# A change to a kernel

A Trainium2 kernel in raw Bass. Each change is traced through the code before it is run; then its result is given, and at the end why.

## The inputs

From the reference program:

~~~python
kernel_name = 'mk_adaln_d1_jaxref_r8_41a9a2'
_drawn_inputs = setup_inputs
def setup_inputs(seed: int=0):
    np.random.seed(seed)
    _w = jnp.asarray
    def _L0_attn_setup():
        import jax, jax.numpy as jnp
        import numpy as np
        NUM_HEADS = 16
        key = jax.random.key(seed)
        k1, k2, k3 = jax.random.split(key, 3)
        B, S, H = (2, 256, 256)
        x = jax.random.normal(k1, (B, S, H), dtype=jnp.float32)
        lim_qkv = (6.0 / (H + 3 * H)) ** 0.5
        lim_out = (6.0 / (H + H)) ** 0.5
        Wqkv = jax.random.uniform(k2, (3 * H, H), jnp.float32, -lim_qkv, lim_qkv)
        bqkv = jnp.zeros((3 * H,), jnp.float32)
        Wout = jax.random.uniform(k3, (H, H), jnp.float32, -lim_out, lim_out)
        bout = jnp.zeros((H,), jnp.float32)
        return {'x': x, 'Wqkv': Wqkv, 'bqkv': bqkv, 'Wout': Wout, 'bout': bout}
    _L0_attn_in = _L0_attn_setup()
    def _L0_ffn_setup():
        import jax, jax.numpy as jnp
        import numpy as np
        E, H, I = (8, 256, 512)
        TOP_K = 1
        B, S = (1, 256)
        key = jax.random.key(seed)
        ks = jax.random.split(key, 7)
        std = 0.02
        return {'hidden_states': jax.random.normal(ks[0], (B, S, H), dtype=jnp.float32), 'router_w': jax.random.normal(ks[1], (E, H), dtype=jnp.float32) * std, 'gate_up_proj': jax.random.normal(ks[2], (E, H, 2 * I), dtype=jnp.float32) * std, 'down_proj': jax.random.normal(ks[3], (E, I, H), dtype=jnp.float32) * std, 'shared_gate_w': jax.random.normal(ks[4], (H, I), dtype=jnp.float32) * std, 'shared_up_w': jax.random.normal(ks[5], (H, I), dtype=jnp.float32) * std, 'shared_down_w': jax.random.normal(ks[6], (I, H), dtype=jnp.float32) * std}
    _L0_ffn_in = _L0_ffn_setup()
    _L0_c = _w((lambda *s: np.random.randn(*s).astype(np.float32) * 0.05)(4, 256))
    _L0_wmod = _w((lambda *s: np.random.randn(*s).astype(np.float32) * 0.05)(256, 6 * 256) * 256 ** (-0.5))
    _d = {'L0_attn_x': _L0_attn_in['x'], 'L0_attn_Wqkv': _L0_attn_in['Wqkv'], 'L0_attn_bqkv': _L0_attn_in['bqkv'], 'L0_attn_Wout': _L0_attn_in['Wout'], 'L0_attn_bout': _L0_attn_in['bout'], 'L0_ffn_router_w': _L0_ffn_in['router_w'], 'L0_ffn_gate_up_proj': _L0_ffn_in['gate_up_proj'], 'L0_ffn_down_proj': _L0_ffn_in['down_proj'], 'L0_ffn_shared_gate_w': _L0_ffn_in['shared_gate_w'], 'L0_ffn_shared_up_w': _L0_ffn_in['shared_up_w'], 'L0_ffn_shared_down_w': _L0_ffn_in['shared_down_w'], 'L0_c': _L0_c, 'L0_wmod': _L0_wmod}
    _x0 = _d['L0_attn_x']
    _d['L0_attn_x'] = jax.random.normal(jax.random.fold_in(jax.random.key(seed), 1), (4, 512, 256), dtype=_x0.dtype)
    del _x0
    return _d
def setup_inputs(seed=0):
    import zlib
    import numpy as np
    out = dict(_drawn_inputs(seed))
    spreads = {'L0_attn_bqkv': (0.0, 0.309), 'L0_attn_bout': (0.0, 0.332)}
    factors = {'L0_ffn_router_w': 8.0,
     'L0_ffn_gate_up_proj': 8.0,
     'L0_ffn_down_proj': 8.0,
     'L0_ffn_shared_gate_w': 8.0,
     'L0_ffn_shared_up_w': 8.0,
     'L0_ffn_shared_down_w': 8.0}
    for name, (base, spread) in spreads.items():
        noise = np.random.default_rng([zlib.crc32(name.encode()), seed]).standard_normal(out[name].shape)
        drawn = base * np.exp(spread * noise) if base else spread * noise
        out[name] = jnp.asarray(drawn.astype(out[name].dtype))
    for name, factor in factors.items():
        out[name] = (out[name] * factor).astype(out[name].dtype)
    return out
~~~

## The kernel

This version passes the check below. Parts that the changes do not touch are left out, as marked.

~~~python
import numpy as np
import concourse.bass as bass
from concourse import mybir
from contextlib import ExitStack
F32, F16, BF16, I32 = mybir.dt.float32, mybir.dt.float16, mybir.dt.bfloat16, mybir.dt.int32
U32 = mybir.dt.uint32
ALU = mybir.AluOpType
ACT = mybir.ActivationFunctionType
AX = mybir.AxisListType
P = 128
B, S, H = 4, 512, 256
NH, HD = 16, 16
E, I = 8, 512
TT = S // P
NT = B * TT
KC = H // P
FC = I // P
RT = NT + E - 1
WS = 64.0
EPS = 1e-5
WE = KC * 2 * I + FC * H
WX = 2 * WE
OOB = 1 << 20
NEG = -1e30
UNITS = 11
BU = 4 * UNITS
CUM = [4, 8, 10, 11]
STEP = 1024
RG = 8
# ... lines 30 to 38 stand in the diff
def place(e):
    return (E - e) * WX + (GAP if E - e >= NEAR else 0)
# ... lines 41 to 44 left out
SIDE = [(1, "max", 0, 1), (4, "v", 1, 0), (5, "stats1", 2, 0), (6, "v", 1, 1),
        (9, "attn", -1, 0), (10, "norm1", 2, 0), (11, "attn", -1, 1),
        (14, "turn", 2, 0), (16, "turn", 2, 1), (19, "out", -1, 0), (21, "out", -1, 1),
        (22, "stats2", -1, 0), (23, "qk", 2, 0), (25, "scale2", -1, 0), (25, "qk", 2, 1), (26, "max", 1, 0),
        (27, "scale2", -1, 1), (29, "scale2", -1, 2), (29, "qk", 2, 2),
        (31, "scale2", -1, 3), (31, "qk", 2, 3),
        (20, "bias", 0, 0), (37, "h2", -1, 0), (39, "h2", -1, 1),
        (42, "route", -1, 0), (2, "expo", -2, 0), (4, "score", -2, 0), (6, "rows", -2, 0), (8, "rows", -2, 1)]
# ... lines 53 to 58 stand in the diff
            if at - (min(early, at - 2) if d == 2 else 0) == n and 0 <= b + d < B]
    if b == B - 1:
        jobs += [(job, c, part) for at, job, c, part in LAST if at == n]
    return jobs
def build(nc, x, wqkvT, bqkv, bqkc, woutT, bout, rwT, gup, down, sgw, suw, sdw, cT, wmod, out):
    ctx = ExitStack()
    with ctx:
        def sb(name, shape, dt=F32):
            return ctx.enter_context(nc.sbuf_tensor(name, shape, dt))
        def sem(name):
            return ctx.enter_context(nc.semaphore(name))
# ... lines 70 to 75 stand in the diff
        rowg = sb("rowg", [P, RG, 2 * H])
# ... lines 77 to 82 stand in the diff
        ffn = W[:, NEAR * WX:NEAR * WX + GAP].bitcast(F32)
        probs = W[:, (E + 1) * WX:(E + 1) * WX + GAP].bitcast(F32)
# ... lines 85 to 99 left out
        it = sb("it", [P, RT])
# ... lines 101 to 114 left out
        mv2 = sb("mv2", [P, NT, 2])
        ve2 = sb("ve2", [P, NT])
        rs2 = sb("rs2", [P, NT])
# ... lines 118 to 124 left out
        top = sb("top", [P, NT])
# ... lines 126 to 149 left out
        srow = sb("srow", [P, NT])
# ... lines 151 to 164 left out
        for _ in range(2):
# ... lines 166 to 172 left out
        bc = early(2 * 3 * H).rearrange("p (r n) -> p r n", r=2)
# ... lines 174 to 240 left out
        s_pv = sem("s_pv")
# ... lines 242 to 247 left out
        s_o = sem("s_o")
        s_x2 = sem("s_x2")
        s_mv2 = sem("s_mv2")
        s_rstd2 = sem("s_rstd2")
        s_hm = sem("s_hm")
        s_h2 = sem("s_h2")
        s_h2v = sem("s_h2v")
        s_expo = sem("s_expo")
        s_rows = sem("s_rows")
        s_rows3 = sem("s_rows3")
        s_h2w = sem("s_h2w")
# ... lines 259 to 261 left out
        s_htd = sem("s_htd")
        s_r = sem("s_r")
# ... lines 264 to 273 stand in the diff
        s_hid = sem("s_hid")
        s_hh = sem("s_hh")
# ... lines 276 to 284 left out
        s_top = sem("s_top")
        s_sg = sem("s_sg")
# ... lines 287 to 312 left out
        def released(job, c, k):
            return {"down": (s_ye, TT * c + 2 * (k + 1)),
                    "max": (s_neg, 2 * c + k + 1), "v": (s_v, TT * c + 2 * (k + 1)),
                    "attn": (s_atl, KC * c + k + 1), "turn": (s_h32, KC * c + k + 1),
# ... lines 317 to 349 stand in the diff
        @block.sync
        def _(sp):
            sp.dma_start(x_sb[:, 0:TT, :], x[0].rearrange("(t p) n -> p t n", p=P)).then_inc(s_x[0], 16)
# ... lines 353 to 388 left out
            def mod_rows(b):
                r = b % 2
                if b >= 2:
                    sp.wait_ge(s_h2, TT * (b - 1))
                sp.dma_start(bc[:, r, :], mod_d[b, 0:3 * H].partition_broadcast(P)).then_inc(s_bc[r], 16)
# ... lines 394 to 396 left out
            def maxima(b, f):
                r = b % 2
                sp.wait_ge(s_ngw, 16 * (2 * b + f + 1))
# ... lines 400 to 415 stand in the diff
                    sp.dma_start(dst[:, I:2 * I], suw[u * P:(u + 1) * P, :]).then_inc(s, 16)
                elif e == E:
                    sp.dma_start(dst, sdw.rearrange("(f p) n -> p f n", p=P)).then_inc(s, 32)
                elif u < 2:
# ... lines 420 to 437 stand in the diff
                    maxima(b, 1)
                if b == 0:
                    sp.wait_ge(s_gbb, 16)
# ... lines 441 to 449 stand in the diff
                    qk_out(1, 0)
# ... lines 451 to 460 left out
                    mod_rows(b + 1)
# ... lines 462 to 467 stand in the diff
                    mod_rows(0)
                    sp.dma_start(gbb[:, :, :], mod_d[:, 3 * H:4 * H].partition_broadcast(P)).then_inc(s_gbb, 16)
            def result(b):
                sp.wait_ge(s_x3, TT * (b + 1))
                sp.dma_start(out[b].rearrange("(t p) n -> p t n", p=P),
# ... lines 473 to 484 stand in the diff
        def _(po):
            g = nc.gpsimd
            n_po = [0]
            def link(ins):
                n_po[0] += 1
                ins.then_inc(s_po, 1)
                po.wait_ge(s_po, n_po[0])
# ... lines 492 to 557 left out
            def bias_x(b):
                po.wait_ge(s_bc[b % 2], 16 * (b // 2 + 1))
                po.wait_ge(s_xn, TT * (b + 1))
                if b == 0:
                    po.wait_ge(s_bias, 48)
# ... lines 563 to 567 left out
            def mask(G, j):
                po.wait_ge(s_exp, UNITS * G + CUM[j])
                d = PT[j][:, :, 0:P]
# ... lines 571 to 577 stand in the diff
                n = TT * b + t
                po.wait_ge(s_srow, b + 1)
# ... lines 580 to 589 stand in the diff
            for u in range(4):
                qk_low(0, u)
            constants()
            for b in range(-1, B):
                for n in range(BU):
                    if b < 0 and n in (14, 26):
# ... lines 596 to 605 stand in the diff
                        elif job == "turn":
# ... lines 607 to 615 left out
                        elif job == "rows":
                            rows(c, 2 * k)
# ... lines 618 to 630 stand in the diff
                g.indirect_dma_start(rowg[:, r % RG, :], None, h2_d,
                                     bass.IndirectOffsetOnAxis(ap=gidx[:, r:r + 1].bitcast(U32), axis=0)
                                     ).then_inc(s_gr[r % RG], 16)
# ... lines 634 to 644 stand in the diff
            for r in range(RT):
                po.wait_ge(s_rye, r + 1)
                g.indirect_dma_start(out.rearrange("b s n -> (b s) n"),
                                     bass.IndirectOffsetOnAxis(ap=sidx[:, r:r + 1].bitcast(U32), axis=0),
                                     ry[r % YR], None, bounds_check=B * S - 1, oob_is_err=False,
                                     compute_op=ALU.add).then_inc(s_add[r % YR], 16)
                if r + RG < RT:
                    gather(r + RG)
            for k in range(YR):
                po.wait_ge(s_add[k], 16 * sum(r % YR == k for r in range(RT)))
        @block.scalar
        def _(ac):
# ... lines 657 to 665 left out
            def h_parts(b, k):
# ... lines 667 to 672 left out
                for dst, s in ((h1[:, 0, k], s_h1h), (h32[:, k], s_h32)):
                    a.activation(dst, side_bank("turn", b, k)[:, :], ACT.Identity, bias=sac[:, k, b:b + 1],
                                 scale=cac[:, k, b:b + 1]).then_inc(s, 1)
            def qk_parts(b, u):
# ... lines 677 to 684 left out
                for dst, s in ((qk16[:, 2 * isk, u // 2], s_qh), (q32[:, u % 2], s_q32)):
                    a.activation(dst, side_bank("qk", b, u)[:, :], ACT.Identity,
                                 bias=bqk[:, 2 * isk + u // 2:2 * isk + u // 2 + 1],
                                 scale=1.0 / WS if isk else 0.25 / WS).then_inc(s, 1)
# ... lines 689 to 703 left out
            def attn_high(b, k):
                ac.wait_ge(s_at, KC * b + k + 1)
                if b and k == 0:
                    ac.wait_ge(s_o, TT * b)
                a.activation(aT[:, 0, k], side_bank("attn", b, k)[:, :], ACT.Copy).then_inc(s_ath, 1)
            def h2_high(b, k):
                ac.wait_ge(s_ht, 2 * b + k + 1)
                a.activation(h2T[:, 0, k, S * b:S * (b + 1)], side_bank("h2", b, k)[:, :], ACT.Copy).then_inc(s_hta, 1)
            def expo(b):
                ac.wait_ge(s_top, b + 1)
                a.activation(ex[:, TT * b:TT * (b + 1)], top[:, TT * b:TT * (b + 1)], ACT.Exp,
                             scale=-1.0).then_inc(s_expo, 1)
            def rows(b):
                ac.wait_ge(s_h2w, 16 * b)
# ... lines 718 to 739 stand in the diff
                    ac.wait_ge(s_pv, 16 * (B - 1))
                if n >= 2:
                    ac.wait_ge(s_hid, n - 1)
                deep = n < FC * DEEP
                a.activation(g32[:, n % 2], up_banks(n)[0][:, :], ACT.Tanh if deep else ACT.Silu,
                             scale=0.5 / WS if deep else 1.0 / WS).then_inc(s_silu, 1)
            def hidden_high(n):
                ac.wait_ge(s_hid, n + 1)
                if n >= FC and n % FC == 0:
                    ac.wait_ge(s_y, TT * (n // FC))
                a.activation(hT[:, 0, n % FC], hid[:, n % 2], ACT.Copy).then_inc(s_hh, 1)
# ... lines 751 to 759 left out
            for b in range(-1, B):
                for n in range(BU):
                    G = NG * b + n // UNITS
# ... lines 763 to 766 left out
                    for job, c, k in side_jobs(b, n):
# ... lines 768 to 773 left out
                        elif job == "h2":
                            h2_high(c, k)
                        elif job == "expo":
                            expo(c)
                        elif job == "up":
# ... lines 779 to 809 stand in the diff
                    ac.wait_ge(s_ry, r - 1)
                a.activation(rhT[:, r % 2, 0].rearrange("p f n -> p (f n)"), T1[:, :],
                             ACT.Copy).then_inc(s_rhh, 1)
            def rows_in_high(r):
# ... lines 814 to 816 left out
                a.activation(xT[r % 2][:, 0:H], T0[:, 0:H], ACT.Copy).then_inc(s_rxh, 1)
# ... lines 818 to 829 left out
        def _(ve):
            v = nc.vector
            n_dv = [0]
            def link(ins):
                n_dv[0] += 1
                ins.then_inc(s_dv, 1)
                ve.wait_ge(s_dv, n_dv[0])
# ... lines 837 to 853 left out
            def v_out(b, k):
# ... lines 855 to 859 left out
                for t in (2 * k, 2 * k + 1):
                    dst = v1[b % 2][:, NH * 17 * t:NH * 17 * (t + 1)].rearrange("p (h d) -> p h d", d=17)
# ... lines 862 to 899 left out
            def normalise(G):
                b, gr = G // NG, G % NG
# ... lines 902 to 908 left out
                dst = an.rearrange("p t (h two d) -> p two t h d", two=2, d=HD)[:, par, :, hp0:hp0 + 4]
                v.tensor_tensor(dst, src[:, :, :, 0:HD], r.unsqueeze(3).to_broadcast([P, TT, 4, HD]),
                                ALU.mult).then_inc(s_nrm, 1)
            def attn_low(b, k):
                ve.wait_ge(s_ath, KC * b + k + 1)
                if b and k == 0:
                    ve.wait_ge(s_o, TT * b)
                v.tensor_tensor(aT[:, 1, k], side_bank("attn", b, k)[:, :], aT[:, 0, k],
                                ALU.subtract).then_inc(s_atl, 1)
            def residual(b, k):
# ... lines 919 to 930 left out
            def stats2(b):
                ve.wait_ge(s_x2, TT * (b + 1))
                for t in range(TT):
                    i = v.bn_stats(st2[:, TT * b + t], x_sb[:, TT * b + t])
                link(i)
                for t in range(TT):
                    i = v.bn_aggr(mv2[:, TT * b + t], st2[:, TT * b + t])
                i.then_inc(s_mv2, 1)
            def scale2(b, t):
                n = TT * b + t
                ve.wait_ge(s_mv2, b + 1)
# ... lines 942 to 951 stand in the diff
                                h2T[:, 0, k, S * b:S * (b + 1)], ALU.subtract).then_inc(s_htd, 1)
            def logits(b):
                ve.wait_ge(s_r, b + 1)
                v.tensor_scalar(lg[:, TT * b:TT * (b + 1), :],
                                side_bank("route", b, 0)[:, 0:TT * E].rearrange("p (t e) -> p t e", t=TT),
                                1.0 / WS, None, ALU.mult).then_inc(s_lg, 1)
                ve.wait_ge(s_lg, b + 1)
                v.tensor_reduce(top[:, TT * b:TT * (b + 1)], lg[:, TT * b:TT * (b + 1), :], AX.X,
                                ALU.max).then_inc(s_top, 1)
            def score(b):
                ve.wait_ge(s_expo, b + 1)
# ... lines 963 to 973 stand in the diff
                ve.wait_ge(s_u, n + 1)
# ... lines 975 to 977 left out
                scale = 1.0 / WS
                if n < FC * DEEP:
                    scale = 0.5 / WS ** 2
                    link(v.scalar_tensor_tensor(g32[:, n % 2], g32[:, n % 2], 1.0, up_banks(n)[0][:, :],
                                                ALU.add, ALU.mult))
                v.scalar_tensor_tensor(hid[:, n % 2], up_banks(n)[1][:, :], scale, g32[:, n % 2],
                                       ALU.mult, ALU.mult).then_inc(s_hid, 1)
            def hidden_low(n):
                ve.wait_ge(s_hh, n + 1)
                ve.wait_ge(s_hid, n + 1)
                if n >= FC and n % FC == 0:
                    ve.wait_ge(s_y, TT * (n // FC))
                v.tensor_tensor(hT[:, 1, n % FC], hid[:, n % 2], hT[:, 0, n % FC], ALU.subtract).then_inc(s_hl, 1)
# ... lines 991 to 993 left out
            def shared_out(b, half):
# ... lines 995 to 1019 left out
            for b in range(-1, B):
                for n in range(BU):
                    G = NG * b + n // UNITS
# ... lines 1023 to 1028 left out
                    for job, c, k in side_jobs(b, n):
# ... lines 1030 to 1049 left out
                        elif job == "route":
                            logits(c)
                        elif job == "up":
                            hidden(FC * c + k)
                        elif job == "hidden":
# ... lines 1055 to 1063 stand in the diff
                ve.wait_ge(s_top, B)
                ve.wait_ge(s_const, 5)
                link(v.tensor_tensor(oh[:, :, :], lg[:, :, :], top[:, :].unsqueeze(2).to_broadcast([P, NT, E]),
# ... lines 1067 to 1073 left out
            def slots():
# ... lines 1075 to 1080 left out
                link(v.tensor_tensor_scan(ends[:, :], onesE[:, :], ntile[:, :], 0.0, ALU.mult, ALU.add))
                link(v.tensor_tensor(base[:, :], ends[:, :], ntile[:, :], ALU.subtract))
                link(v.tensor_scalar(base[:, :], base[:, :], float(P), None, ALU.mult))
                link(v.tensor_tensor(posf[:, :, :], rank, base[:, :].unsqueeze(1).to_broadcast([P, NT, E]),
# ... lines 1085 to 1090 stand in the diff
                link(v.tensor_tensor(poslo[:, :], posr[:, :], poshi[:, :], ALU.subtract))
                link(v.tensor_tensor(ohh[:, :, :], itp[:, :].unsqueeze(1).to_broadcast([P, NT, RT]),
                                     poshi[:, :].unsqueeze(2).to_broadcast([P, NT, RT]), ALU.is_equal))
                v.tensor_tensor(ohv[:, :, :], ohh[:, :, :], idp[:, :].unsqueeze(2).to_broadcast([P, NT, RT]),
                                ALU.mult).then_inc(s_pos, 1)
# ... lines 1096 to 1099 left out
            def experts():
                link(v.tensor_tensor(tec[:, :, :], it[:, :].unsqueeze(2).to_broadcast([P, RT, E]),
                                     ends[:, :].unsqueeze(1).to_broadcast([P, RT, E]), ALU.is_ge))
                link(v.tensor_reduce(tef[:, :], tec[:, :, :], AX.X, ALU.add))
                link(v.tensor_scalar(teg[:, :], tef[:, :], E - NEAR + 0.5, float(GAP), ALU.is_lt, ALU.mult))
                link(v.tensor_scalar(tef[:, :], tef[:, :], -float(WX), float(E * WX), ALU.mult, ALU.add))
                v.tensor_tensor(te_i[:, :], tef[:, :], teg[:, :], ALU.add).then_inc(s_te, 1)
            def places():
                ve.wait_ge(s_inv, 1)
                inv = T1[:, H:H + RT]
# ... lines 1110 to 1151 stand in the diff
            def routed_low(r):
                ve.wait_ge(s_rhh, r + 1)
                v.tensor_tensor(rhT[:, r % 2, 1].rearrange("p f n -> p (f n)"), T1[:, :],
                                rhT[:, r % 2, 0].rearrange("p f n -> p (f n)"), ALU.subtract).then_inc(s_rhl, 1)
            def routed_out(r):
# ... lines 1157 to 1159 left out
                v.scalar_tensor_tensor(ry[r % YR], [T2, OTb][r % 2][:, 0:H], 1.0 / WS, rowg[:, r % RG, H:2 * H],
                                       ALU.mult, ALU.mult).then_inc(s_rye, 1)
# ... lines 1162 to 1180 left out
        def _(pe):
# ... lines 1182 to 1251 left out
            def scores_t(N):
# ... lines 1253 to 1260 left out
                before = [n for n in range(max(N - 3, 0), N) if t_bank(n) is t_bank(N)]
# ... lines 1262 to 1271 left out
            def values(G, j):
                b, gr = G // NG, G % NG
# ... lines 1274 to 1293 left out
            def attn_turn(b, k):
                pe.wait_ge(s_nrm, NG * (b + 1))
                if b == B - 1:
                    pe.wait_ge(s_exp, BU * B)
                for t in range(TT):
                    q = t_.transpose(side_bank("attn", b, k)[:, P * t:P * (t + 1)],
                                     an[:, t, P * k:P * (k + 1)], ident[:, :])
                q.then_inc(s_at, 1)
            def output(b, half):
                pe.wait_ge(s_atl, KC * (b + 1))
                if b == 0:
                    pe.wait_ge(s_wl, 2)
                for t in (2 * half, 2 * half + 1):
                    sl = slice(P * t, P * (t + 1))
                    split_mm(side_bank("out", b, half)[:, H * (t % 2):H * (t % 2 + 1)],
                             [(aT[:, 0, k, sl], aT[:, 1, k, sl], wo16[:, 0, k], wo16[:, 1, k])
                              for k in range(KC)]).then_inc(s_o, 1)
            def h2_turn(b, k):
# ... lines 1312 to 1319 stand in the diff
                q.then_inc(s_ht, 1)
            def router(b):
                pe.wait_ge(s_htd, KC * (b + 1))
                for t in range(TT):
                    sl = slice(S * b + P * t, S * b + P * (t + 1))
                    q = split_mm(side_bank("route", b, 0)[:, E * t:E * (t + 1)],
                                 [(h2T[:, 0, k, sl], h2T[:, 1, k, sl], rw16[:, 0, k], rw16[:, 1, k])
                                  for k in range(KC)])
                q.then_inc(s_r, 1)
            def we(e, part, k_or_f, lo, n, is_down=False):
                c = place(e) + part * WE + (KC * 2 * I + H * k_or_f if is_down else 2 * I * k_or_f) + lo
                return W[:, c:c + n]
            def shared_up(n):
                b, f = n // FC, n % FC
# ... lines 1334 to 1340 stand in the diff
                else:
                    pe.wait_ge(s_hid, n - 1)
                if n == FC * DEEP + 1:
# ... lines 1344 to 1349 left out
            def shared_down(b, half):
                pe.wait_ge(s_hl, FC * (b + 1))
                if b == DEEP:
                    pe.wait_ge(s_x2, TT * (B - 1) + 2 * (half + 1))
                elif b > DEEP:
                    pe.wait_ge(s_ye, TT * (b - 1) + 2 * (half + 1))
                for t in (2 * half, 2 * half + 1):
                    y = (M1 if b < DEEP else [T2, OTb][half])[:, H * (t % 2):H * (t % 2 + 1)]
                    sl = slice(P * t, P * (t + 1))
                    split_mm(y, [(hT[:, 0, f, sl], hT[:, 1, f, sl], we(E, 0, f, 0, H, True),
                                  we(E, 1, f, 0, H, True)) for f in range(FC)]).then_inc(s_y, 1)
# ... lines 1361 to 1369 left out
            for b in range(-1, B):
                for n in range(BU):
                    G = NG * b + n // UNITS
# ... lines 1373 to 1412 left out
            def ranks():
# ... lines 1414 to 1426 left out
            def inverse():
                pe.wait_ge(s_pos, 1)
                for t in range(NT):
                    if t % 4 == 0:
                        pe.wait_ge(s_ohl, t // 4 + 1)
                    q = t_.matmul(T1[:, H:H + RT], ohl[:, t], ohv[:, t], start=(t == 0), stop=(t == NT - 1))
                q.then_inc(s_inv, 1)
            def rows_turn(r):
                pe.wait_ge(s_gr[r % RG], 16 * (r // RG + 1))
                if r:
                    pe.wait_ge(s_rxe, r)
# ... lines 1438 to 1466 stand in the diff
                    c = 2 * I * k + half
                    pairs.append((xT[r % 2][:, P * k:P * (k + 1)], xT[r % 2][:, H + P * k:H + P * (k + 1)],
                                  W[:, bass.ds(off + c, I)], W[:, bass.ds(off + (c + WE), I)]))
# ... lines 1470 to 1479 left out
            def down_rows(r, off):
# ... lines 1481 to 1486 left out
                for f in range(FC):
                    c = KC * 2 * I + H * f
                    pairs.append((rhT[:, r % 2, 0, f], rhT[:, r % 2, 1, f],
# ... lines 1490 to 1497 stand in the diff
                    hidden_turn(r - 1)
                if r < RT:
                    offs[r] = t_.value_load(te_i[0:1, r:r + 1], min_val=0, max_val=E * WX + GAP)
# ... lines 1501 to 1537 left out
~~~

## The check

Each version is built for the chip and then run in the instruction-level simulator with its race detector on. The run must end, and the outputs must be finite and agree with the reference within bounds. A version can fail by a data race, a semaphore race, a deadlock, NaN or inf, wrong values, a read of memory that it has not written, or a refusal by the build. The simulator fills memory that was never written with NaN and refuses most reads of bytes that still belong to an earlier tile.

## Change 1, to the kernel above

~~~diff
--- before.py
+++ after.py
@@ -30,9 +30,10 @@
 YR = 4
 NEAR = 3
 GAP = 10240
-SPLIT_AT = 5
 DEEP = 1
-POOL_UNITS = (9, 11, 13, 15, 17, 19, 21, 23, 25)
+DIRECT = 9
+BOUNCED = 3 * (E + 1) - DIRECT
+POOL_LOW = (0, 1, 2, 4, 6, 9, 10, 12, 14, 15, 17)
 NG = 4
 def group_heads(g):
     return g % 2, 4 * (g // 2)
@@ -53,6 +54,11 @@
 LAST = [(3, "up", 0, 0), (7, "hidden", 0, 0), (8, "up", 0, 1), (12, "hidden", 0, 1), (13, "up", 0, 2),
         (17, "hidden", 0, 2), (18, "up", 0, 3), (24, "hidden", 0, 3), (28, "down", 0, 0),
         (31, "down", 0, 1)]
+SPLITS = {-1: {20: 0, 30: 1, 36: 2},
+          0: {2: 3, 7: 4, 12: 5, 17: 6, 21: 7},
+          1: {2: 8, 7: 9, 12: 10, 17: 11, 21: 12},
+          2: {2: 13, 7: 14, 12: 15, 17: 16, 21: 17, 28: 18, 33: 19, 38: 20},
+          3: {5: 21, 8: 22, 14: 23, 17: 24, 23: 25, 27: 26}}
 def side_jobs(b, n):
     early = 6 if b < 0 else 0
     jobs = [(job, b + d, part) for at, job, d, part in SIDE
@@ -70,6 +76,7 @@
         qk_d = nc.dram_tensor("qk_d", [2, 2, NH, 3, HD, S], F16).ap()
         ng_d = nc.dram_tensor("ng_d", [2, 2, 2, 32, P], F16).ap()
         mod_d = nc.dram_tensor("mod_d", [B, 4 * H], F32).ap()
+        w_d = nc.dram_tensor("w_d", [BOUNCED, P, 2, STEP], F16).ap()
         h2_d = nc.dram_tensor("h2_d", [B * S, 2 * H], F32).ap()
         W = sb("W", [P, (E + 1) * WX + GAP], F16)
         x_sb = sb("x_sb", [P, NT, H])
@@ -77,6 +84,8 @@
         o1 = rowg[:, 4:6, :].rearrange("p r (t n) -> p (r t) n", t=2)
         h2f = o1
         h2s = rowg[:, 6:8, :].rearrange("p r (t n) -> p (r t) n", t=2)
+        ob = [rowg[:, 2 * k:2 * k + 2, :].rearrange("p r n -> p (r n)").bitcast(F16).rearrange("p (s n) -> p s n", s=2)
+              for k in range(2)]
         ohl = rowg[:, 0:2, :].rearrange("p r n -> p (r n)").bitcast(F16).rearrange("p (t n) -> p t n", t=NT)
         h2T = sb("h2T", [P, 2, KC, B * S], F16)
         stage = sb("stage", [P, 3, STEP])
@@ -264,10 +273,13 @@
         s_lg = sem("s_lg")
         s_dv = sem("s_dv")
         s_po = sem("s_po")
-        s_eld = [sem(f"s_eld{r}") for r in range(4)]
+        s_eld = [sem(f"s_eld{r}") for r in range(3)]
         s_eh = sem("s_eh")
+        s_es = sem("s_es")
         s_el = sem("s_el")
         s_elp = sem("s_elp")
+        s_bw = sem("s_bw")
+        s_wld = sem("s_wld")
         s_g = sem("s_g")
         s_u = sem("s_u")
         s_silu = sem("s_silu")
@@ -317,33 +329,24 @@
                     "out": (s_x2, TT * c + 2 * (k + 1)), "qk": (s_q32, 4 * c + k + 1),
                     "h2": (s_htd, 2 * c + k + 1), "route": (s_lg, c + 1)}[job]
         unit_list = [(E - i, u) for i in (0, 1, 2, 3, 4, 8, 5, 6, 7) for u in range(3)]
-        def split_done(n):
-            by_pool = n in POOL_UNITS
-            return (s_elp if by_pool else s_el,
-                    sum((m in POOL_UNITS) == by_pool for m in range(n + 1)))
-        def slot(n):
-            return n % 3 if n < 12 else (n - 12) % 4
-        def staged(n):
-            if slot(n) < 3:
-                return stage[:, slot(n), :].rearrange("p (s n) -> p s n", s=4)
-            return h2T[:, :, :, 0:S].bitcast(F32).rearrange("p a k n -> p (a k) n")
-        def loaded_count(n):
-            return 32 * sum(slot(m) == slot(n) for m in range(n + 1))
+        def unit(k):
+            return k + DIRECT if k < BOUNCED else k - BOUNCED
+        def low_done(k):
+            by_pool = k in POOL_LOW
+            return (s_elp if by_pool else s_el, sum((m in POOL_LOW) == by_pool for m in range(k + 1)))
+        def staged(k):
+            return stage[:, k % 3, :].rearrange("p (s n) -> p s n", s=4)
         def weights(n, part):
             e, u = unit_list[n]
             c = place(e) + STEP * u + part * WE
             return W[:, c:c + STEP].rearrange("p (s n) -> p s n", s=4)
+        def split_part(k, part):
+            if k < BOUNCED:
+                return ob[k % 2][:, part].rearrange("p (s n) -> p s n", s=4)
+            return weights(unit(k), part)
         def up_banks(n):
             return (S0, S1) if n < FC * DEEP or n % 2 == 0 else (M0, M1)
         NU = len(unit_list)
-        def early_splits(b, gr):
-            if b == B - 2:
-                return range(gr, gr + 1) if gr < 3 else range(0)
-            if b == B - 1:
-                return range(3 + 2 * gr, 5 + 2 * gr) if gr < 3 else range(0)
-            return range(0)
-        def ffn_splits(n):
-            return (2, 2, 1, 2, 1, 1, 2, 2, 1, 2, 1, 1)[n - FC * DEEP]
         gu_v = gup.rearrange("e (k p) n -> e k p n", p=P)
         dn_v = down.rearrange("e (f p) n -> e p f n", p=P)
         block = ctx.enter_context(nc.Block())
@@ -400,16 +403,13 @@
                 src = ng_d[r, f].rearrange("s (two i t) q -> two s i (t q)", two=2, i=4)
                 for par in range(2):
                     sp.dma_start(qs[r][P - 2:P, 4 * f:4 * f + 4, par], src[par]).then_inc(s_ng[r][f], 16)
-            def expert_load(n):
-                e, u = unit_list[n]
-                if n == 0:
+            def stage_load(k):
+                e, u = unit_list[unit(k)]
+                if k == 0:
                     sp.wait_ge(s_mp, 1)
-                before = [m for m in range(n) if slot(m) == slot(n)]
-                if before:
-                    sp.wait_ge(*split_done(before[-1]))
-                elif n >= 12:
-                    sp.wait_ge(s_u, FC)
-                dst, s = staged(n), s_eld[slot(n)]
+                if k >= 3:
+                    sp.wait_ge(*low_done(k - 3))
+                dst, s = staged(k), s_eld[k % 3]
                 if e == E and u < 2:
                     dst = dst.rearrange("p s n -> p (s n)")
                     sp.dma_start(dst[:, 0:I], sgw[u * P:(u + 1) * P, :]).then_inc(s, 16)
@@ -420,18 +420,24 @@
                     sp.dma_start(dst, gu_v[e, u].rearrange("p (s n) -> p s n", s=4)).then_inc(s, 32)
                 else:
                     sp.dma_start(dst, dn_v[e]).then_inc(s, 32)
+            def halves_out(k):
+                sp.wait_ge(*low_done(k))
+                sp.dma_start(w_d[k], ob[k % 2]).then_inc(s_bw, 16)
+            def halves_in(k):
+                e, u = unit_list[unit(k)]
+                c = place(e)
+                dst = W[:, c:c + WX].rearrange("p (s n) -> p s n", s=2)[:, :, STEP * u:STEP * (u + 1)]
+                sp.dma_start(dst, w_d[k]).then_inc(s_wld, 16)
             def rows_out(b):
-                if b < B - 1:
-                    sp.wait_ge(s_rows, TT * (b + 1))
-                else:
-                    sp.wait_ge(s_rows3, TT)
+                sp.wait_ge(s_rows, TT * (b + 1))
                 sp.dma_start(h2_d[S * b:S * (b + 1), 0:H].rearrange("(t p) n -> p t n", p=P),
                              h2s).then_inc(s_h2w, 16)
             qk_out(0, 0)
             stacks(0, 0)
             qk_out(0, 1)
             stacks(0, 1)
-            loaded = 0
+            for k in range(3):
+                stage_load(k)
             for b in range(-1, B):
                 if b >= 0:
                     maxima_out(b, 1)
@@ -441,9 +447,13 @@
                     for c in range(B):
                         sp.dma_start(h2_d[S * c:S * (c + 1), H:2 * H].rearrange("(t p) n -> p t n", p=P),
                                      gbb[:, c].unsqueeze(1).to_broadcast([P, TT, H])).then_inc(s_gw, 16)
-                while loaded < {-1: 0, 0: 3, 1: 3, 2: 6, 3: 12}[b]:
-                    expert_load(loaded)
-                    loaded += 1
+                if b == B - 1:
+                    for k in range(BOUNCED + 3, NU):
+                        stage_load(k)
+                elif b >= 0:
+                    for k in range(3 + 5 * b, 8 + 5 * b):
+                        halves_out(k)
+                        stage_load(k + 3)
                 if b >= 2:
                     rows_out(b - 2)
                 if b < 0:
@@ -462,6 +472,9 @@
                 if b + 2 < B:
                     stacks(b + 2, 1)
                 if b < 0:
+                    for k in range(3):
+                        halves_out(k)
+                        stage_load(k + 3)
                     sp.wait_ge(s_m4, 1)
                     sp.dma_start(mod_d[:, :], m4[:, :]).then_inc(s_md, 16)
                     sp.wait_ge(s_md, 16)
@@ -473,12 +486,17 @@
                              x_sb[:, TT * b:TT * (b + 1), :]).then_inc(s_out, 16)
             for b in range(DEEP):
                 result(b)
-            for n in range(loaded, NU):
-                if n == 14:
-                    rows_out(B - 2)
-                if n == 23:
-                    rows_out(B - 1)
-                expert_load(n)
+            sp.wait_ge(s_bw, 16 * BOUNCED)
+            sp.wait_ge(s_pv, 16 * B)
+            for k in range(0, 9):
+                halves_in(k)
+            rows_out(B - 2)
+            sp.wait_ge(s_o, NT)
+            for k in range(9, 12):
+                halves_in(k)
+            sp.wait_ge(s_h2v, TT)
+            for k in range(12, BOUNCED):
+                halves_in(k)
             for b in range(DEEP, B):
                 result(b)
         @block.gpsimd
@@ -571,7 +589,7 @@
                 g.affine_select(out=d, in_=d, compare_op=ALU.is_ge, fill=0.0, base=0,
                                 pattern=[[0, 4], [1, P]], channel_multiplier=-1).then_inc(s_msk, 1)
             def modulate2(b, t):
-                po.wait_ge(s_hm, TT * b + t + 1 - (2 if b == B - 1 else 0))
+                po.wait_ge(s_hm, TT * b + t + 1)
                 link(g.tensor_tensor(h2f[:, t], h2f[:, t], bc[:, b % 2, 2 * H:3 * H], ALU.mult))
                 g.tensor_tensor(h2f[:, t], h2f[:, t], bc[:, b % 2, H:2 * H], ALU.add).then_inc(s_h2, 1)
             def rows(b, t):
@@ -580,10 +598,11 @@
                 if b and t == 0:
                     po.wait_ge(s_h2w, 16 * b)
                 g.tensor_scalar(h2s[:, t], h2f[:, t], srow[:, n:n + 1], 0.0, ALU.mult, ALU.add).then_inc(s_rows, 1)
-            def split_low(n):
-                po.wait_ge(s_eh, n + 1)
-                link(g.tensor_scalar(staged(n), staged(n), WS, 0.0, ALU.mult, ALU.add))
-                g.tensor_tensor(weights(n, 1), staged(n), weights(n, 0), ALU.subtract).then_inc(s_elp, 1)
+            def split_low(k):
+                if k not in POOL_LOW:
+                    return
+                po.wait_ge(s_es, sum(m in POOL_LOW for m in range(k + 1)))
+                g.tensor_tensor(split_part(k, 1), staged(k), split_part(k, 0), ALU.subtract).then_inc(s_elp, 1)
             rstd(ve1, mv1, rs1, 0, s_mv, s_rstd)
             h_low(0, 0)
             h_low(0, 1)
@@ -596,10 +615,8 @@
                         modulation_rows(n == 26)
                     if b >= 0 and n % UNITS + 1 in CUM:
                         mask(NG * b + n // UNITS, CUM.index(n % UNITS + 1))
-                    if n % UNITS == (SPLIT_AT if b == B - 1 else 8):
-                        for u in early_splits(b, n // UNITS):
-                            if u in POOL_UNITS:
-                                split_low(u)
+                    if n in SPLITS[b]:
+                        split_low(SPLITS[b][n])
                     for job, c, k in side_jobs(b, n):
                         if job == "stats1":
                             rstd(ve1, mv1, rs1, c, s_mv, s_rstd)
@@ -618,13 +635,7 @@
                             rows(c, 2 * k + 1)
             for t in range(TT):
                 rows(B - 2, t)
-            for n in (9, 11):
-                split_low(n)
             rstd(ve2, mv2, rs2, B - 1, s_mv2, s_rstd2)
-            for t in (2, 3):
-                modulate2(B - 1, t)
-            for n in (13, 15, 17, 19):
-                split_low(n)
             def gather(r):
                 if r >= RG:
                     po.wait_ge(s_rye, r - RG + 1)
@@ -634,11 +645,7 @@
             po.wait_ge(s_gi, 1)
             po.wait_ge(s_gw, 16 * B)
             po.wait_ge(s_h2w, 16 * B)
-            for r in range(4):
-                gather(r)
-            for n in (21, 23, 25):
-                split_low(n)
-            for r in range(4, RG):
+            for r in range(RG):
                 gather(r)
             po.wait_ge(s_si, 1)
             po.wait_ge(s_out, 16 * B)
@@ -718,22 +725,23 @@
                 for t in range(TT):
                     n = TT * b + t
                     a.activation(h2s[:, t], h2f[:, t], ACT.Copy, scale=srow[:, n:n + 1]).then_inc(s_rows3, 1)
-            def split_high(n):
-                ac.wait_ge(s_eld[slot(n)], loaded_count(n))
+                ac.wait_ge(s_rows3, TT)
+                ac.dma_start(h2_d[S * b:S * (b + 1), 0:H].rearrange("(t p) n -> p t n", p=P), h2s).then_inc(s_h2w, 16)
+            def split_high(k):
+                ac.wait_ge(s_eld[k % 3], 32 * (k // 3 + 1))
+                n = unit(k)
+                if 2 <= k < BOUNCED:
+                    ac.wait_ge(s_bw, 16 * (k - 1))
                 if n == 0:
                     ac.wait_ge(s_v, NT)
                     ac.wait_ge(s_qkw[1][0], 16 * 12)
                     ac.wait_ge(s_qkw[1][1], 16 * 12)
                 elif n == 6:
                     ac.wait_ge(s_pv, 16 * (B - 1))
-                elif n == 9:
-                    ac.wait_ge(s_pv, 16 * B)
-                elif n == 18:
-                    ac.wait_ge(s_o, NT)
-                elif n == 21:
-                    ac.wait_ge(s_h2, TT * (B - 1) + 2)
-                    ac.wait_ge(s_h2v, 2)
-                a.activation(weights(n, 0), staged(n), ACT.Copy, scale=WS).then_inc(s_eh, 1)
+                a.activation(split_part(k, 0), staged(k), ACT.Copy, scale=WS).then_inc(s_eh, 1)
+                if k in POOL_LOW:
+                    ac.wait_ge(s_eh, k + 1)
+                    a.activation(staged(k), staged(k), ACT.Copy, scale=WS).then_inc(s_es, 1)
             def silu(n):
                 ac.wait_ge(s_g, n + 1)
                 if n == 0:
@@ -779,31 +787,34 @@
                             silu(FC * c + k)
                         elif job == "hidden":
                             hidden_high(FC * c + k)
-                    if n % UNITS == (SPLIT_AT if b == B - 1 else 8):
-                        for u in early_splits(b, n // UNITS):
-                            split_high(u)
+                    if n in SPLITS[b]:
+                        split_high(SPLITS[b][n])
             outs(NG * B - 1)
             expo(B - 2)
-            split = 9
-            for n in range(FC * DEEP, NT):
+            silu(4)
+            attn_high(B - 1, 0)
+            attn_high(B - 1, 1)
+            hidden_high(4)
+            for n in range(5, 8):
                 silu(n)
-                if n == 9:
-                    ac.wait_ge(s_top, B)
-                    a.activation(srow[:, TT * (B - 1):NT], top[:, TT * (B - 1):NT], ACT.Sigmoid).then_inc(s_sg, 1)
-                    ac.wait_ge(s_sg, 1)
-                    rows(B - 1)
-                if n > FC * DEEP:
-                    hidden_high(n - 1)
-                if n == 4:
-                    attn_high(B - 1, 0)
-                    attn_high(B - 1, 1)
-                if n == 8:
-                    h2_high(B - 1, 0)
-                    h2_high(B - 1, 1)
-                for _ in range(ffn_splits(n)):
-                    split_high(split)
-                    split += 1
-            hidden_high(NT - 1)
+                hidden_high(n)
+            silu(8)
+            h2_high(B - 1, 0)
+            h2_high(B - 1, 1)
+            silu(9)
+            ac.wait_ge(s_top, B)
+            a.activation(srow[:, TT * (B - 1):NT], top[:, TT * (B - 1):NT], ACT.Sigmoid).then_inc(s_sg, 1)
+            ac.wait_ge(s_sg, 1)
+            rows(B - 1)
+            hidden_high(8)
+            for n in range(10, 14):
+                silu(n)
+                hidden_high(n - 1)
+            hidden_high(12)
+            hidden_high(13)
+            for n in (14, 15):
+                silu(n)
+                hidden_high(n)
             def routed_high(r):
                 ac.wait_ge(s_rht, r + 1)
                 if r >= 2:
@@ -942,10 +953,18 @@
                 ve.wait_ge(s_rstd2, b + 1)
                 v.tensor_scalar(h2f[:, t], x_sb[:, n], mv2[:, n, 0:1], rs2[:, n:n + 1],
                                 ALU.subtract, ALU.mult).then_inc(s_hm, 1)
-            def modulate2(b, t):
+            def centre2(b):
+                for t in range(TT):
+                    n = TT * b + t
+                    v.scalar_tensor_tensor(h2f[:, t], x_sb[:, n], mv2[:, n, 0:1], bc[:, b % 2, 2 * H:3 * H],
+                                           ALU.subtract, ALU.mult).then_inc(s_hm, 1)
+            def modulate2(b):
                 ve.wait_ge(s_hm, TT * (b + 1))
-                link(v.tensor_tensor(h2f[:, t], h2f[:, t], bc[:, b % 2, 2 * H:3 * H], ALU.mult))
-                v.tensor_tensor(h2f[:, t], h2f[:, t], bc[:, b % 2, H:2 * H], ALU.add).then_inc(s_h2v, 1)
+                ve.wait_ge(s_rstd2, b + 1)
+                for t in range(TT):
+                    n = TT * b + t
+                    v.scalar_tensor_tensor(h2f[:, t], h2f[:, t], rs2[:, n:n + 1], bc[:, b % 2, H:2 * H],
+                                           ALU.mult, ALU.add).then_inc(s_h2v, 1)
             def h2_low(b, k):
                 ve.wait_ge(s_hta, 2 * b + k + 1)
                 v.tensor_tensor(h2T[:, 1, k, S * b:S * (b + 1)], side_bank("h2", b, k)[:, :],
@@ -963,11 +982,11 @@
                 c = slice(TT * b, TT * (b + 1))
                 link(v.tensor_scalar(ex[:, c], ex[:, c], 1.0, None, ALU.add))
                 v.reciprocal(srow[:, c], ex[:, c]).then_inc(s_srow, 1)
-            def split_low(n):
-                if n in POOL_UNITS:
+            def split_low(k):
+                if k in POOL_LOW:
                     return
-                ve.wait_ge(s_eh, n + 1)
-                v.scalar_tensor_tensor(weights(n, 1), staged(n), WS, weights(n, 0), ALU.mult,
+                ve.wait_ge(s_eh, k + 1)
+                v.scalar_tensor_tensor(split_part(k, 1), staged(k), WS, split_part(k, 0), ALU.mult,
                                        ALU.subtract).then_inc(s_el, 1)
             def hidden(n):
                 ve.wait_ge(s_silu, n + 1)
@@ -1055,9 +1074,8 @@
                             hidden_low(FC * c + k)
                         elif job == "down":
                             shared_out(c, k)
-                    if n % UNITS == (SPLIT_AT if b == B - 1 else 8):
-                        for u in early_splits(b, n // UNITS):
-                            split_low(u)
+                    if n in SPLITS[b]:
+                        split_low(SPLITS[b][n])
             normalise(NG * B - 1)
             score(B - 2)
             def route():
@@ -1085,6 +1103,7 @@
                                      ALU.add))
                 link(v.tensor_tensor(posf[:, :, :], posf[:, :, :], oh[:, :, :], ALU.mult))
                 link(v.tensor_reduce(posr[:, :], posf[:, :, :], AX.X, ALU.add))
+            def one_hots():
                 link(v.tensor_copy(pos_i[:, :], posr[:, :]))
                 link(v.tensor_scalar(pos_i[:, :], pos_i[:, :], ~(P - 1), None, ALU.bitwise_and))
                 link(v.tensor_copy(poshi[:, :], pos_i[:, :]))
@@ -1110,42 +1129,48 @@
                 v.tensor_scalar(gidx[:, :], inv, -1.0, 0.0, ALU.add, ALU.max).then_inc(s_gi, 1)
                 link(v.tensor_scalar(pad[:, :], inv, 0.5, float(OOB), ALU.is_lt, ALU.mult))
                 v.scalar_tensor_tensor(sidx[:, :], inv, -1.0, pad[:, :], ALU.add, ALU.add).then_inc(s_si, 1)
-            split = 9
-            for n in range(FC * DEEP, NT):
+            hidden(4)
+            attn_low(B - 1, 0)
+            attn_low(B - 1, 1)
+            hidden_low(4)
+            hidden(5)
+            residual(B - 1, 0)
+            residual(B - 1, 1)
+            stats2(B - 1)
+            hidden(6)
+            hidden_low(5)
+            centre2(B - 1)
+            hidden(7)
+            modulate2(B - 1)
+            hidden_low(6)
+            hidden_low(7)
+            hidden(8)
+            h2_low(B - 1, 0)
+            h2_low(B - 1, 1)
+            hidden(9)
+            logits(B - 1)
+            route()
+            shared_out(1, 0)
+            hidden_low(8)
+            slots()
+            hidden_low(9)
+            hidden(10)
+            one_hots()
+            hidden(11)
+            shared_out(1, 1)
+            hidden_low(10)
+            hidden_low(11)
+            places()
+            hidden(12)
+            experts()
+            hidden(13)
+            shared_out(2, 0)
+            shared_out(2, 1)
+            hidden_low(12)
+            hidden_low(13)
+            for n in (14, 15):
                 hidden(n)
-                if n > FC * DEEP:
-                    hidden_low(n - 1)
-                if n == 4:
-                    attn_low(B - 1, 0)
-                    attn_low(B - 1, 1)
-                if n == 5:
-                    residual(B - 1, 0)
-                    residual(B - 1, 1)
-                    stats2(B - 1)
-                if n == 6:
-                    for t in (2, 3, 0, 1):
-                        scale2(B - 1, t)
-                    for t in (0, 1):
-                        modulate2(B - 1, t)
-                if n == 8:
-                    h2_low(B - 1, 0)
-                    h2_low(B - 1, 1)
-                    shared_out(1, 0)
-                    logits(B - 1)
-                    route()
-                    shared_out(1, 1)
-                if n == 9:
-                    slots()
-                if n == 11:
-                    places()
-                    experts()
-                if n == 13:
-                    shared_out(2, 0)
-                    shared_out(2, 1)
-                for _ in range(ffn_splits(n)):
-                    split_low(split)
-                    split += 1
-            hidden_low(NT - 1)
+                hidden_low(n)
             def rows_in_low(r):
                 ve.wait_ge(s_rxh, r + 1)
                 v.tensor_tensor(xT[r % 2][:, H:2 * H], T0[:, 0:H], xT[r % 2][:, 0:H], ALU.subtract).then_inc(s_rxe, 1)
@@ -1312,8 +1337,7 @@
                 if b < B - 1:
                     pe.wait_ge(s_h2, TT * (b + 1))
                 else:
-                    pe.wait_ge(s_h2, TT * b + 2)
-                    pe.wait_ge(s_h2v, 2)
+                    pe.wait_ge(s_h2v, TT)
                 for t in range(TT):
                     q = t_.transpose(side_bank("h2", b, k)[:, P * t:P * (t + 1)], h2f[:, t, P * k:P * (k + 1)],
                                      ident[:, :])
@@ -1334,7 +1358,7 @@
                 tok = slice(S * b, S * (b + 1))
                 gk, uk = up_banks(n)
                 if n == 0:
-                    pe.wait_ge(*split_done(2))
+                    pe.wait_ge(*low_done(BOUNCED + 2))
                     pe.wait_ge(s_mx, BU * B)
                 elif n <= FC * DEEP:
                     pe.wait_ge(s_hid, n)
@@ -1438,29 +1462,29 @@
                 for k in range(KC):
                     q = t_.transpose(T0[:, P * k:P * (k + 1)], rowg[:, r % RG, P * k:P * (k + 1)], ident[:, :])
                 q.then_inc(s_rxt, 1)
-            for n in range(FC * DEEP, NT):
-                if n == NT - 1:
-                    rows_turn(0)
+            shared_up(4)
+            attn_turn(B - 1, 0)
+            attn_turn(B - 1, 1)
+            shared_up(5)
+            output(B - 1, 0)
+            output(B - 1, 1)
+            for n in range(6, 10):
                 shared_up(n)
-                if n == 4:
-                    attn_turn(B - 1, 0)
-                    attn_turn(B - 1, 1)
-                if n == 5:
-                    output(B - 1, 0)
-                    output(B - 1, 1)
-                if n == 8:
-                    shared_down(1, 0)
-                    h2_turn(B - 1, 0)
-                    h2_turn(B - 1, 1)
-                    shared_down(1, 1)
-                    router(B - 1)
-                if n == 9:
-                    ranks()
-                if n == 11:
-                    inverse()
-                if n == 12:
-                    shared_down(2, 0)
-                    shared_down(2, 1)
+            h2_turn(B - 1, 0)
+            h2_turn(B - 1, 1)
+            shared_down(1, 0)
+            router(B - 1)
+            shared_down(1, 1)
+            ranks()
+            for n in range(10, 13):
+                shared_up(n)
+            inverse()
+            shared_up(13)
+            shared_down(2, 0)
+            shared_down(2, 1)
+            shared_up(14)
+            rows_turn(0)
+            shared_up(15)
             def up_half(r, off, half, bk, s):
                 pairs = []
                 for k in range(KC):
@@ -1490,8 +1514,8 @@
                                   W[:, bass.ds(off + c, H)], W[:, bass.ds(off + (c + WE), H)]))
                 split_mm([T2, OTb][r % 2][:, 0:H], pairs).then_inc(s_ry, 1)
             pe.wait_ge(s_te, 1)
-            pe.wait_ge(s_el, NU - len(POOL_UNITS))
-            pe.wait_ge(s_elp, len(POOL_UNITS))
+            pe.wait_ge(*low_done(NU - 1))
+            pe.wait_ge(s_wld, 16 * BOUNCED)
             offs = {}
             for r in range(RT + 1):
                 if r:
~~~

### Trace

1. Hunks in order.
   - Constants: `DIRECT = 9`, `BOUNCED = 27 - 9 = 18`, and an 11-entry `POOL_LOW`.
   - `SPLITS` places k = 0..26.
   - `w_d` is a new DRAM tensor, and `ob` is laid over `rowg` slots 0:2 and 2:4.
   - Semaphores: `s_eld` shrinks to three; `s_es`, `s_bw` and `s_wld` are new.
   - Helpers: `unit`, `low_done`, `staged` and `split_part`.
   - SP: `stage_load`, `halves_out` and `halves_in`; the last `rows_out` moves to ACT.
   - Pool: `split_low` is reduced to a subtract, and the tail loses its splits and `modulate2(B-1)`.
   - ACT: `split_high` writes `ob` or `W`, and its tail is rewritten.
   - DVE: new `centre2` and `modulate2`, `one_hots` is separated, and the tail is rewritten.
   - PE: `h2_turn` waits on `s_h2v`, the tail is rewritten, and the final waits change.

2. Shapes. Two `rowg` slots hold 1024 fp32 words, or 2048 fp16, so `ob[k]` is [P,2,1024] and matches `w_d[k]`. `WE = 2*1024 + 4*256 = 3072 = 3*STEP`. `halves_in` therefore writes columns `place(e)+STEP*u` and the same plus `WE`, exactly the two parts of `weights`. `unit(0)=9`, `unit(17)=26`, `unit(18)=0` and `unit(26)=8`: all 27 units, once each.

3. Stage slots. Load k waits `low_done(k-3)`, and ACT waits 32*(k//3+1). For k=0 that is 32, for k=13 it is 160 and for k=26 it is 288, each the slot's own count. For a Pool k, ACT scales in place only after `ac.wait_ge(s_eh, k + 1)`, then raises `s_es`. Pool waits its ordinal in `POOL_LOW` before subtracting, so both staged and high parts are ready.

4. Are the counts at the end right? Every `POOL_LOW` entry is below 18, so `low_done(26)` is `s_el >= 16`, which is 27 minus 11. `low_done(20)` is `s_el >= 10`, covering k=18..20, the shared expert's units. Bounced units are covered by `s_wld` 288, and `s_bw` 288 precedes every `halves_in`.

5. Does SP deadlock? In b=0 it stores k=3..7 and loads 6..10; b=1 stores 8..12, and b=2 stores 13..17. ACT at k=10 needs `s_bw` 144, so stores 0..8, and store 8 follows the split at b=1, n=2. In b=3, load 26 waits `low_done(23)`, issued at n=14, ahead of split 26 at n=27. No cycle appears. What raises `s_mp` for the earlier `stage_load(0)` is left out.

6. `ob` shares bytes with `ohl`, written in the DVE tail. `hidden(10)` waits for `silu(10)`, which ACT issues after `rows(B - 1)`, behind `ac.wait_ge(s_h2w, 16 * b)` = 48. The third `s_h2w` DMA comes from `rows_out(B - 2)`, after SP's `s_bw` 288. `one_hots` follows `hidden(10)`, so this reuse is closed.

7. Reuse of `ob` by ACT: split k waits `s_bw >= 16*(k-1)`. At k=2 that is 16. Can store 1 contribute to it? SP issues store 1 after `low_done(1)` with no wait on store 0's completion. The Trainium skill (DMA, why a DMA increments its semaphore by 16) says two DMAs in flight on one semaphore can satisfy such a wait before the earlier has landed. Fifteen increments of store 0 and one of store 1 would meet it. This is a possible semaphore race, though the splits are many slots apart.

8. Tail of `W`. `halves_in(0..8)` waits `s_pv` 64, 9..11 wait `s_o` NT, and 12..17 wait `s_h2v` 4. Those match the removed guards for units 9, 18 and 21, since DVE now does all of `modulate2(B-1)`. The ACT-issued row store comes after `s_rows3` 4, and after `s_h2w` 48, so its increments do not mix with the earlier ones.

9. Tail interlock. PE does up 4, attention turns, up 5, output, then ups 6..9. ACT does silu 4, attention, high 4, then silu and high 5..7. DVE `hidden(6)` precedes `hidden_low(5)` and supplies `s_hid` 7 for high 6; `hidden(7)` then gets silu 7. `modulate2` needs only Pool's `rstd`, and PE reaches `h2_turn` after up 9, which needs `s_hid` 8. It proceeds.

10. DVE in `stats2(B - 1)`: the last `bn_aggr` group writes `mv2[:, 12..15]` and raises `s_mv2` to 4, with no wait inside. Next come `hidden(6)`, `hidden_low(5)` and `centre2(B - 1)`. `centre2` reads `mv2[:, n, 0:1]` as a pointer scalar. The removed call went through `scale2`, which had `ve.wait_ge(s_mv2, b + 1)` and `ve.wait_ge(s_rstd2, b + 1)`. `centre2` has neither.

11. Does another wait cover it? `hidden(6)` waits `s_u` 7 and `s_silu` 7. `silu(6)` waits `s_g` 7 and `s_hid` 5, and PE's up 6 waits `s_hid` 5. `hidden_low(5)` waits `s_hid` 6, from `hidden(5)`, and `s_hh` 6, from ACT's `hidden_high(5)` behind it; `hidden(5)` is issued before `stats2`. Lines 975 to 977 are left out, but the one engine that waits on `s_mv2` for 4 is Pool, in `rstd`, and its answer `s_rstd2` 4 is first awaited in `modulate2`, later. No DVE instruction after `stats2` has its completion awaited by then.

12. Could DVE program order suffice? The Trainium skill (VectorE, the DRAIN) says the pipeline flush does not make a same-engine read-after-write safe. It also measures that one intervening DVE op removes the stale read, so real values may well come out right. The check asks for ordering, however. `hidden_low(n)` carries `ve.wait_ge(s_hid, n + 1)` on DVE's own result even where another `hidden` stands between. Nothing in `centre2` plays that part.

13. The same omission touches `h2f`. Pool's `rows(B - 2, t)` reads it after the loop, before the final `rstd`. `scale2`'s wait on `s_rstd2` ordered those reads ahead of the overwrite; `centre2` overwrites `h2f` without it. The residual's body, which may guard the aliased `o1`, is left out, so this half stays open.

14. New operands. `scalar_tensor_tensor` with SBUF tensors is a form DVE already uses, and `tensor_scalar` there already takes a [P,1] fp32 scalar. In `modulate2`, the wait `s_hm` 16 covers `centre2`'s results, and (x-mean)*scale*rstd+shift is the same algebra.

15. Ranking. The unsynchronised read of `mv2` in `centre2` is present on every schedule. The shared `s_bw` count of step 7 is met earlier in time, but depends on two stores overlapping. The forecast is a data race between `bn_aggr` and `centre2`, with the semaphore race as the alternative.

Verdict before the run: it fails with a data race (chance of passing: 17 in 100).

### Result

The version failed with a semaphore race.

~~~text
SemaphoreRace: Activation (I-1034) waits for semaphore $190 s_bw >= 16, which can be met by SP (I-130) (incremented it to 16) and also by SP (I-134) (incremented it to 32): on hardware the wait may pass after either.
~~~

## Trying a fix

Step 7 found it: ACT's wait at k=2 is I-1034, `s_bw >= 16`; stores 0 and 1 are I-130 and I-134. SP must order each store behind its predecessor's completion. Also mended: steps 10 and 13's missing waits in `centre2`, and ACT's duplicated `hidden_high(12)`, which overcounts `s_hh`.

~~~diff
--- before.py
+++ after.py
@@ -422,4 +422,6 @@
                     sp.dma_start(dst, dn_v[e]).then_inc(s, 32)
             def halves_out(k):
+                if k:
+                    sp.wait_ge(s_bw, 16 * k)
                 sp.wait_ge(*low_done(k))
                 sp.dma_start(w_d[k], ob[k % 2]).then_inc(s_bw, 16)
@@ -811,5 +813,4 @@
                 silu(n)
                 hidden_high(n - 1)
-            hidden_high(12)
             hidden_high(13)
             for n in (14, 15):
@@ -955,4 +956,6 @@
                                 ALU.subtract, ALU.mult).then_inc(s_hm, 1)
             def centre2(b):
+                ve.wait_ge(s_mv2, b + 1)
+                ve.wait_ge(s_rows, TT * b)
                 for t in range(TT):
                     n = TT * b + t
~~~

Store k now follows all 16*k earlier increments, so an increment that ACT's wait did not count follows those it counted. `centre2` waits for `s_mv2` 4 and `s_rows` 12, both final totals raised without needing `centre2`. ACT now raises `s_hh` once per n, so `hidden_low(13)` follows its own high part. No new cycle appears. Left-out PSUM bank assignments and `W` aliases, now overwritten by SP's DMAs, remain the main risk. Chance of passing: 70 in 100.

The patched version passed the check.

The run confirms that the three edits together pass the check; the patched version was not run on a chip. It proves neither the `centre2` waits nor the removed `hidden_high(12)` alone. The patch cures the race but adds more order than needed: SP gives up overlapping consecutive stores. "SP must order each store behind its predecessor's completion" is too strong, since one semaphore per `ob` buffer would do.

## Why change 1 failed

The deciding rule is in the Trainium skill (DMA, semaphore increments by 16): with two DMAs in flight on one semaphore, a multiple of 16 below their total does not prove that the first has landed. For such DMAs, an increment that a wait did not count is safe only if it is ordered after the wait or after the increments that were counted. Before the change ACT wrote the high parts straight into `W`, so there was no `ob` buffer whose store had to land before ACT reused it.

A chip could be harmed: a partial count from store 1 could let ACT overwrite `ob[0]` while store 0 still reads it on another DMA engine, and `w_d[0]` would hold wrong weights. How often that happens was not run.

The trace in hindsight. Step 7 found the fault with correct numbers. Step 15 ranked it wrongly, saying it "depends on two stores overlapping". Nothing orders store 1's increments after those of store 0 or after ACT's wait, so the ambiguity exists on every schedule, and by step 15's own words it is met earlier. Step 7's "many slots apart" is no ordering either.

The missing `s_mv2` wait of steps 10 to 12 stands in the printed code, and the patched version adds `ve.wait_ge(s_mv2, b + 1)`. No run showed it as a failure. Two DVE instructions stand between, so the skill's measurement leaves chip harm there unproven. For step 13 the patched version adds a wait on `s_rows`; whether the left-out residual lines already gave that order stays open.

Step 9 stopped at `h2_turn` and missed a further fault. The loop `for n in range(10, 14)` already ends with `hidden_high(12)`, and `hidden_high(12)` follows again. The repeat brings `s_hh` to 14, so `hidden_low(13)` may read `hT[:, 0, 1]` before `hidden_high(13)` writes it. The patched version drops the repeat. No run showed this fault.

To carry over. When a change adds DMAs that share one semaphore, check for every intermediate wait whether a later DMA can be issued before the awaited one completes. If it can, and nothing orders it after the wait itself, treat it as a semaphore race on every schedule and rank it by where it is first met.
